# A change to a kernel

A Trainium2 kernel in raw Bass. Each change is traced through the code before it is run; then its result is given, and at the end why.

## The inputs

From the reference program:

~~~python
kernel_name = 'mk_hybrid_d1_jaxref_r8_9f1d19'
~~~

The reference program's inputs, by name, type and shape:

~~~text
L0_attn_a_x: float32 [4, 512, 256]
L0_attn_a_Wq: float32 [256, 256]
L0_attn_a_bq: float32 [256]
L0_attn_a_Wk: float32 [256, 256]
L0_attn_a_bk: float32 [256]
L0_attn_a_Wv: float32 [256, 256]
L0_attn_a_bv: float32 [256]
L0_attn_a_Wo: float32 [256, 256]
L0_attn_a_bo: float32 [256]
L0_attn_b_Wv: float32 [256, 256]
L0_attn_b_Wg: float32 [256, 256]
L0_attn_b_bg: float32 [256]
L0_attn_b_Wq: float32 [256, 256]
L0_attn_b_bq: float32 [256]
L0_attn_b_Wo: float32 [256, 256]
L0_ffn_W1: float32 [1024, 256]
L0_ffn_W2: float32 [256, 1024]
L0_ffn_W3: float32 [1024, 256]
~~~

## The kernel

This version passes the check below. Parts that the changes do not touch are left out, as marked.

~~~python
from contextlib import ExitStack
import concourse.bass as bass
from concourse import mybir
F32 = mybir.dt.float32
F32R = mybir.dt.float32r
ALU = mybir.AluOpType
ACT = mybir.ActivationFunctionType
AX = mybir.AxisListType
P = 128
BATCH, SEQ, D = 4, 512, 256
HEADS, HD = 16, 16
HID = 1024
TT = SEQ // P
KD = D // P
GROUPS = 4
GH = HEADS // GROUPS
PAIRS = HEADS // 2
FT = HID // P
STEPS = PAIRS * TT
LEAD = 13
LAST_GROUP = BATCH * GROUPS
TAIL = 2 * (STEPS * BATCH - LEAD)
TAIL_BANKS = (2, 4, 5, 3, 0, 1)
LN_AT = (30, 0)
QK_AT = ((2, 4), (6, 8), (10, 12), (14, 16))
OUT_AT = ((18,), (22, 24))
V_AT = ((20,), (26, 28))
MAX_AT = 5
NORM_AT = (24, 19, 19)
STAT_AT = (18, 12, 12)
PLACE_AT = 29
SPLIT_AT = STEPS - LEAD
HALF = 64
KROWS, MROW = 3 * HD, 3 * HD
ROW_OF = ((0, 0, 1), (0, 1, 0))
LAG = 2
DMA = 16
EPS = 1e-5
DECAY = 0.95
HAD_AT = (4, 5, 6, 8)
FILL = 384
MSCALE = float((1.0 - DECAY) ** 0.5)
QI, KI = 0, 1
QDMAS = 6 * DMA
def build(nc, x, wq, wk, wv, wo, bqk_d, bv, bo, mv_, mg, mq, bgq_d, mo, w1, w2, w3, ident_d, had_d, out):
    ctx = ExitStack()
    with ctx:
        def sb(name, shape, dt=F32):
            return ctx.enter_context(nc.sbuf_tensor(name, shape, dt))
        def sem(name):
            return ctx.enter_context(nc.semaphore(name))
        X = sb("X", [P, BATCH * TT, D])
        XNs = sb("XNs", [P, TT, D])
        xf = sb("xf", [P, KD, SEQ])
        xTh = sb("xTh", [P, 2, KD, SEQ], F32R)
        xTl = sb("xTl", [P, 2, KD, SEQ], F32R)
        ring = sb("ring", [P, 2, 2, PAIRS, SEQ], F32R)
        PR = sb("PR", [P, 8, SEQ])
# ... lines 59 to 63 left out
        OT = sb("OT", [P, SEQ // 32, 32])
        OTn = sb("OTn", [P, SEQ // 32, 32])
        AOf = sb("AOf", [P, SEQ])
        AOh = sb("AOh", [P, 4, SEQ], F32R)
        AOl = sb("AOl", [P, 4, SEQ], F32R)
# ... lines 69 to 72 left out
        W2h = sb("W2h", [P, FT, D], F32R)
        W2l = sb("W2l", [P, FT, D], F32R)
# ... lines 75 to 92 left out
        PS = ctx.enter_context(nc.psum_tensor("PS", [P, 8, SEQ], F32))
        KQ0, QK0 = 0, 3
        QK_BANK, V_BANK, HAD_BANK = (2, 6, 7, 0), (1, 2), (0, 1, 2, 6)
        OB, MB = PS[:, 6, :], PS[:, 7, :]
        def kq_bank(j):
            return KQ0 + j % 3 if j < TAIL else TAIL_BANKS[(j - TAIL) % 6]
        wscr = nc.dram_tensor("weight_scratch", [3, P, KD * HID], F32, kind="Internal").ap()
        W_UP, W_LIN, W_MEM = range(3)
        def parts(slot):
            v = ring[:, :, :, :, :].rearrange("p u q a n -> p (u q a n)")
            n = KD * HID
            return v[:, 2 * slot * n:(2 * slot + 1) * n], v[:, (2 * slot + 1) * n:(2 * slot + 2) * n]
        def quarter(slot, i):
            return tuple(v[:, i * SEQ:(i + 1) * SEQ] for v in parts(slot))
# ... lines 107 to 115 left out
        bst_done, mom_done, veps_done, rstd_done, xns_ready, lnT_ready, x_f, x_hi, x_lo = (
            sem(n) for n in ("bst_done", "mom_done", "veps_done", "rstd_done", "xns_ready", "lnT_ready", "x_f", "x_hi",
                             "x_lo"))
# ... lines 119 to 123 left out
        st_ready, exp_done, av_done, ot_done, rec_done, otn_done, aof_ready, aoh_done, aol_done, wo_ready, x_done = (
            sem(n) for n in ("st_ready", "exp_done", "av_done", "ot_done", "rec_done", "otn_done", "aof_ready",
                             "aoh_done", "aol_done", "wo_ready", "x_done"))
        scr_w = [sem(f"scr_w{g}") for g in range(3)]
        w_in = [sem(f"w_in{g}") for g in range(3)]
        lhi_done, llo_done, mem_hi, mem_lo = (sem(n) for n in ("lhi_done", "llo_done", "mem_hi", "mem_lo"))
        g_ready, u_ready, sg_done, hf_done, hh_done, hl_done, y_ready = (
            sem(n) for n in ("g_ready", "u_ready", "sg_done", "hf_done", "hh_done", "hl_done", "y_ready"))
# ... lines 132 to 134 left out
        out_done = sem("out_done")
        def rows(qk, n_part, blk):
            return [slice(HALF * blk + i, HALF * blk + KROWS, 3) for i, p in enumerate(ROW_OF[qk]) if p == n_part]
        def by_half(v, raw):
            if raw:
                return v.rearrange("p (c k b) -> p c b k", b=2, k=HALF)
            return v.rearrange("p k (c n) -> p (k c) n", n=P).rearrange("p c (b k) -> p c b k", b=2)
        def split_tile(b, n, part):
            t, more = ((qh, AOh), (ql, AOl))[part]
            return more[:, n % 2, :] if b == 0 and n > 1 else t[:, n % 2, :]
        def ring_rows(b, n, part):
            mt, qk = n // 2, n % 2
            return [(ring[r, b % 2, qk, 4 * mt:4 * mt + 4, :].bitcast(F32),
                     split_tile(b, n, part)[HALF * blk:HALF * blk + HALF, :].bitcast(F32))
                    for blk in range(2) for r in rows(qk, part, blk)]
        def hadamard_part(j):
            return X[:, 2 * TT + 2 * j:2 * TT + 2 * j + 2, :].rearrange("p t n -> p (t n)")
        block = ctx.enter_context(nc.Block())
        @block.sync
        def _(sp):
            xv = x.rearrange("b (t p) d -> b p t d", p=P)
            for t in range(2):
                sp.dma_start(X[:, t, :], xv[0, :, t, :]).then_inc(first_in[t], DMA)
            sp.dma_start(qf[:, 0, :].rearrange("p (k n) -> p k n", k=KD),
                         wq.rearrange("(k p) n -> p k n", p=P)).then_inc(wq_in, DMA)
            sp.dma_start(ident[:, :], ident_d).then_inc(ident_in, DMA)
            sp.dma_start(PR[:, 0:4, :].rearrange("p a (u n) -> p (a u) n", n=D),
                         w2.rearrange("(f p) n -> p f n", p=P)).then_inc(w2_in, DMA)
            sp.dma_start(had[:, :], had_d).then_inc(w2_in, DMA)
            sp.dma_start(X[:, TT:2 * TT, :], xv[1, :, :, :]).then_inc(x_in[1], DMA)
            sp.dma_start(bvt[:, :], bv.partition_broadcast(P)).then_inc(const_in, DMA)
            sp.dma_start(bot[:, :], bo.partition_broadcast(P)).then_inc(const_in, DMA)
            sp.dma_start(bgq[:, :], bgq_d).then_inc(const_in, DMA)
            sp.wait_ge(one_done, 1)
            for u in range(2):
                for blk in range(2):
                    r = HALF * blk + MROW
                    sp.dma_start(ring[r:r + 2, u, KI, :, :].bitcast(F32),
                                 AOf[0:2, :].unsqueeze(1).broadcast_to([2, PAIRS, SEQ])).then_inc(ones_in, DMA)
            def ring_load(b, n):
                for part in range(2):
                    sp.wait_ge((qk_hi, qk_lo)[part], 4 * b + n + 1)
                    for args in ring_rows(b, n, part):
                        sp.dma_start(*args).then_inc(ring_in[n], DMA)
            def max_rows(S):
                b, g = S // GROUPS, S % GROUPS
                sp.wait_ge(mt_ready, S + 1)
                for blk in range(2):
                    r = HALF * blk + MROW
                    sp.dma_start(ring[r:r + 2, b % 2, QI, 2 * g:2 * g + 2, :].bitcast(F32),
                                 mT[16 * blk:16 * blk + 16, :]).then_inc(mrow_in, DMA)
            def weights_in(w):
                sp.wait_ge(scr_w[w], (4 if w == W_MEM else 1) * DMA)
                sp.dma_start(parts(w)[1].bitcast(F32), wscr[w, :, :]).then_inc(w_in[w], DMA)
            def layout(w, j, k, src):
                sp.dma_start(wscr[w, :, j * SEQ:(j + k) * SEQ].rearrange("p (k n) -> p k n", k=KD),
                             src.rearrange("(k p) n -> p k n", p=P)).then_inc(scr_w[w], DMA)
            ring_load(0, 0)
            for n in range(2):
                sp.wait_ge(ring_in[n], QDMAS)
            ring_load(0, 2)
            ring_load(0, 3)
            max_rows(0)
            for b in range(BATCH):
                for s in range(STEPS):
                    if b == 0 and s == 0:
                        layout(W_UP, 0, 4, w1)
                        layout(W_LIN, 0, 4, w3)
                    if b == 0 and s == 9:
                        sp.wait_ge(w2l_done, FT // 2)
                        for c in range(2, BATCH):
                            sp.dma_start(X[:, c * TT:(c + 1) * TT, :], xv[c, :, :, :]).then_inc(x_in[c], DMA)
                    if b == BATCH - 1 and s == 0:
                        sp.wait_ge(st_ready, 2 * STEPS * b)
                        weights_in(W_UP)
                        weights_in(W_LIN)
                    if s % 8 == MAX_AT:
                        S = (STEPS * b + s + LEAD) // 8 - 1
                        if S < LAST_GROUP:
                            max_rows(S)
                    if b == 0 and s == 24:
                        for j, src in enumerate((mv_, mg, mq, mo)):
                            layout(W_MEM, j, 1, src)
                    if b < BATCH - 1:
                        for n in range(4):
                            if s == QK_AT[n][-1] + 2:
                                ring_load(b + 1, n)
            sp.wait_ge(st_ready, 2 * STEPS * BATCH)
            weights_in(W_MEM)
            ov = out.rearrange("b (t p) d -> b p t d", p=P)
            for c in range(BATCH):
                for half in range(2):
                    sp.wait_ge(x_done, 2 * (3 * BATCH + c) + half + 1)
                    sp.dma_start(ov[c, :, 2 * half:2 * half + 2, :], X[:, c * TT + 2 * half:c * TT + 2 * half + 2, :])\
                        .then_inc(out_done, DMA)
            sp.wait_ge(out_done, 2 * DMA * BATCH)
        @block.tensor
        def _(pe):
            def mm(dst, lhsT, rhs, start, stop):
                return nc.tensor.matmul(dst, lhsT, rhs, start=start, stop=stop, skip_group_check=True)
            def split_mm(dst, pairs, start=True, stop=True):
                n = 3 * len(pairs)
                ops = [(l, r) for ll, lh, rl, rh in pairs for l, r in ((ll, rh), (lh, rl), (lh, rh))]
                for i, (l, r) in enumerate(ops):
                    last = mm(dst, l, r, start and i == 0, stop and i == n - 1)
                return last
            def ln_transpose(dt, bank):
                for t in range(TT):
                    last = nc.tensor.transpose(bank[:, t * P:(t + 1) * P], XNs[:, t, dt * P:(dt + 1) * P], ident[:, :])
                last.then_inc(lnT_ready, 1)
            def xt(par, kt):
                return xTl[:, par, kt, :], xTh[:, par, kt, :]
            def project_qk(b, n, part, bank=MB):
                w, m = n % 2, n // 2 * P
                ops = [(1, 1, 0), (0, 1, 0), (0, 0, 0), (1, 1, 1), (0, 1, 1), (0, 0, 1)]
                if b == 0:
                    ops = [(1, 1, 0), (0, 1, 0), (1, 1, 1), (0, 1, 1), (0, 0, 0), (0, 0, 1)]
                for i in part:
                    lo, r, kt = ops[i]
                    if n == 0 and lo:
                        pe.wait_ge(x_hi, 2 * b + kt + 1)
                    if n == 0 and not r:
                        pe.wait_ge(x_lo, 2 * b + kt + 1)
                    lhsT = (WAl if lo else WAh)[:, w, kt, m:m + P]
                    last = mm(bank, lhsT, xt(0, kt)[r], i == 0, i == 5)
                if 5 in part:
                    last.then_inc(qk_ready, 1)
            def project_v(b, half, part, bank=MB):
                ops = [(t, kt, l, w) for t in range(2) for kt in range(KD) for l, w in ((0, WAh), (1, WAl), (1, WAh))]
                for i in range(6 * part, 6 * part + 6):
                    t, kt, l, w = ops[i]
                    tok = (2 * half + t) * P
                    last = mm(bank[:, t * D:(t + 1) * D], xt(0, kt)[l][:, tok:tok + P], w[:, 2, kt, :],
                              i % 6 == 0, i % 6 == 5)
                if part == 1:
                    last.then_inc(v_ready, 1)
            def out_projection(half, part, bank=MB):
                for t in range(2):
                    ts = slice((2 * half + t) * P, (2 * half + t + 1) * P)
                    last = split_mm(bank[:, t * D:(t + 1) * D],
                                    [(AOl[:, 2 + part, ts], AOh[:, 2 + part, ts], WOl[:, part, :], WOh[:, part, :])],
                                    part == 0 and t == 0, part == 1)
                if part == 1:
                    last.then_inc(wo_ready, 1)
            def score_qk(U, h):
                b, p, t = U // STEPS, U % STEPS // TT, U % TT
                i, blk = 2 * U + h, 1 - h
                r = HALF * blk
                mm(PS[:, QK0 + i % 3, :], ring[r:r + KROWS, b % 2, QI, p, t * P:(t + 1) * P],
                   ring[r:r + KROWS, b % 2, KI, p, :], True, True).then_inc(s1_ready, 1)
            def score_kq(K, h):
                b, S, i = K // STEPS, K // 8, K % 8
                kt, p = i // 2, 2 * (S % GROUPS) + i % 2
                j, r = 2 * K + h, HALF * h
                mm(PS[:, kq_bank(j), :], ring[r:r + MROW + 2, b % 2, KI, p, kt * P:(kt + 1) * P],
                   ring[r:r + MROW + 2, b % 2, QI, p, :], True, True).then_inc(st_ready, 1)
            def wait_qk(U, h):
                if U % 16 == 0 and h == 0:
                    b, mt = U // STEPS, U % STEPS // 16
                    pe.wait_ge(ring_in[2 * mt], QDMAS * (b + 1))
                    pe.wait_ge(ring_in[2 * mt + 1], QDMAS * (b + 1))
                if 2 * U + h >= 3:
                    pe.wait_ge(max_done, 2 * U + h - 2)
            def wait_kq(K, h):
                if K % 8 == 0 and h == 0:
                    pe.wait_ge(mrow_in, 2 * DMA * (K // 8 + 1))
                if K == 0 and h == 0:
                    pe.wait_ge(ones_in, 4 * DMA)
                j = 2 * K + h
                if TAIL < j < TAIL + 4:
                    pe.wait_ge(max_done, 2 * STEPS * BATCH - 3 + j - TAIL)
                elif j > TAIL:
                    pe.wait_ge(exp_done, j - 5)
                elif j >= 3:
                    pe.wait_ge(exp_done, j - 2)
            def weigh_values(a):
                S, kt = a // 4, a % 4
                g = S % GROUPS
                pe.wait_ge(exp_done, 4 * a + 4)
                if kt == 0:
                    pe.wait_ge(vp_ready, S + 1)
                    if S:
                        pe.wait_ge(ot_done, S)
                for j in range(GH):
                    last = mm(OB[32 * j:32 * j + 32, :], Vp[:, kt, GH * g + j, :], PR[:, (4 * a + j) % 8, :],
                              kt == 0, kt == TT - 1)
                last.then_inc(av_done, 1)
            def keep_busy(count, bank, n):
                for _ in range(count):
                    mm(bank[:, 0:n], AOf[:, 0:P], AOf[:, 0:n], True, True)
# ... lines 325 to 351 left out
            for U in range(LEAD):
# ... lines 353 to 358 left out
                if U in HAD_AT:
                    j = HAD_AT.index(U)
                    mm(PS[:, HAD_BANK[j], :], had[:, :], PR[:, 4 + j, :], True, True).then_inc(had_ready, 1)
                elif U < 8:
                    keep_busy(1, MB, FILL)
                elif U == LEAD - 2:
                    pe.wait_ge(xns_ready, 1)
                    pe.wait_ge(mt_ready, 1)
                    ln_transpose(0, MB)
                else:
                    pe.wait_ge(w2h_done, 3)
                    keep_busy(1, PS[:, 2, :], FILL)
                if U == 8:
                    pe.wait_ge(ml_done, 1)
                    nc.tensor.transpose(MB[0:32, 0:P], ms[:, :, :, :].rearrange("p a b k -> p (a b k)"), ident[:, :])\
                        .then_inc(mps_ready, 1)
            pe.wait_ge(w2h_done, FT // 2)
            def shared_bank(K, b, s):
                more, turned = b < BATCH - 1, K + LEAD
# ... lines 378 to 384 left out
                if s % 8 == MAX_AT:
                    S = turned // 8 - 1
                    if S < LAST_GROUP:
# ... lines 388 to 397 left out
                        elif s // 8 == 2:
                            pe.wait_ge(x_done, 2 * b - 1)
                        elif more:
                            pe.wait_ge(v_copied, 2 * (b + 2))
                        nc.tensor.transpose(MB[0:32, 0:P], ms[:, :, :, :].rearrange("p a b k -> p (a b k)"),
                                            ident[:, :]).then_inc(mps_ready, 1)
                for n in range(4):
                    if s in QK_AT[n] and more:
                        if s == QK_AT[n][0]:
                            if n == 0:
                                pe.wait_ge(x_f, 2 * (b + 1))
                            elif n == 2:
                                pe.wait_ge(qk_f, 4 * b + 2)
                            else:
                                pe.wait_ge(mt_ready, turned // 8)
                        i = 3 * QK_AT[n].index(s)
                        project_qk(b + 1, n, range(i, i + 3))
                if s == OUT_AT[0][0] and b:
                    pe.wait_ge(aol_done, 2 * b)
                    if more:
                        pe.wait_ge(qk_f, 4 * b + 4)
                    else:
                        pe.wait_ge(mt_ready, turned // 8)
                    for part in range(2):
                        out_projection(0, part)
                if s in OUT_AT[1] and b:
                    if s == OUT_AT[1][0]:
                        pe.wait_ge(mt_ready, turned // 8)
                    out_projection(1, OUT_AT[1].index(s))
                if s == V_AT[0][0] and more:
                    if b:
                        pe.wait_ge(x_done, 2 * b - 1)
                    else:
                        pe.wait_ge(qk_f, 4)
                    for part in range(2):
                        project_v(b + 1, 0, part)
                if s in V_AT[1] and more:
                    if s == V_AT[1][0] and b:
                        pe.wait_ge(x_done, 2 * b)
                    elif s == V_AT[1][0]:
                        pe.wait_ge(mt_ready, turned // 8)
                    project_v(b + 1, 1, V_AT[1].index(s))
            for K in range(STEPS * BATCH):
                b, s = K // STEPS, K % STEPS
                for h in range(2):
                    wait_kq(K, h)
                    if K + LEAD < STEPS * BATCH:
                        wait_qk(K + LEAD, h)
                    score_kq(K, h)
                    if K + LEAD < STEPS * BATCH:
                        score_qk(K + LEAD, h)
                shared_bank(K, b, s)
                if K % 2 and K >= 3:
                    weigh_values((K - 3) // 2)
            weigh_values(STEPS * BATCH // 2 - 1)
            def attention_out():
                pe.wait_ge(aol_done, 2 * BATCH)
                for half in range(2):
                    for part in range(2):
                        out_projection(half, part, PS[:, 6 + half, :])
            def ffn_chunk(n, f0, par, last, left=None, left_at=0):
                w1h, w1l = (v.rearrange("p (k n) -> p k n", k=KD) for v in parts(W_UP))
                w3h, w3l = (v.rearrange("p (k n) -> p k n", k=KD) for v in parts(W_LIN))
                def down(f):
                    if f == 0:
                        pe.wait_ge(x_done, 2 * (n + BATCH) - 2 * (n == 0))
                    pe.wait_ge(hl_done, FT * f0 + f + 1)
                    for t in range(TT):
                        ts = slice(t * P, (t + 1) * P)
                        last_ = split_mm(PS[:, 4 + t // 2, t % 2 * D:(t % 2 + 1) * D],
                                         [(AOl[:, f % 4, ts], AOh[:, f % 4, ts], W2l[:, f, :], W2h[:, f, :])],
                                         f == 0 and t % 2 == 0, f == FT - 1)
                        if f == FT - 1 and t % 2:
                            last_.then_inc(y_ready, 1)
                pe.wait_ge(x_hi, 2 * (n + BATCH + 1))
                for f in range(FT):
                    fs = slice(f * P, (f + 1) * P)
                    if FT * f0 + f >= 2:
                        pe.wait_ge(hf_done, FT * f0 + f - 1)
                    banks = ((f % 2, w1l, w1h, g_ready), (2 + f % 2, w3l, w3h, u_ready))
                    if f == 0:
                        for bank, wl, wh, ready in banks:
                            for k in range(KD):
                                mm(PS[:, bank, :], wl[:, k, fs], xTh[:, par, k, :], k == 0, False)
                                mm(PS[:, bank, :], wh[:, k, fs], xTh[:, par, k, :], False, False)
                        for k in range(KD):
                            pe.wait_ge(x_lo, 2 * (n + BATCH) + k + 1)
                            for bank, wl, wh, ready in banks:
                                last_ = mm(PS[:, bank, :], wh[:, k, fs], xTl[:, par, k, :], False, k == KD - 1)
                                if k == KD - 1:
                                    last_.then_inc(ready, 1)
                    for bank, wl, wh, ready in banks[:2 if f else 0]:
                        split_mm(PS[:, bank, :], [(wl[:, k, fs], wh[:, k, fs]) + xt(par, k) for k in range(KD)])\
                            .then_inc(ready, 1)
                    if left and f == left_at:
                        left()
                    if f >= LAG:
                        down(f - LAG)
                    if f == 4 and not last:
                        pe.wait_ge(xns_ready, n + BATCH + 1)
                        if n == 0:
                            pe.wait_ge(x_done, 2 * BATCH)
                        ln_transpose(0, PS[:, 6, :])
                        ln_transpose(1, PS[:, 7, :])
                for f in range(FT - LAG, FT):
                    down(f)
            def memory_phase():
                wh, wl = (v.rearrange("p (w k n) -> p w k n", w=4, k=KD) for v in parts(W_MEM))
                tiles = ((1, bg_ready), (0, bv_ready), (2, bq_ready))
                def products(par, m, w, x_lo_part, x_hi_part, ready=None):
                    ms_ = slice(m * P, (m + 1) * P)
                    ops = [(wt[:, w, k, ms_], xTh[:, par, k, :]) for k in range(KD) for wt in (wl, wh)] * x_hi_part
                    ops += [(wh[:, w, k, ms_], xTl[:, par, k, :]) for k in range(KD)] * x_lo_part
                    for i, (l, r) in enumerate(ops):
                        last = mm(PS[:, 3 * m + w, :], l, r, i == 0 and x_hi_part, i == len(ops) - 1 and x_lo_part)
                    if ready:
                        last.then_inc(ready, 1)
                def load_out(c, m):
                    pe.wait_ge(ll_done, KD * c + m + 1)
                    for t in range(TT):
                        ts = slice(t * P, (t + 1) * P)
                        last = split_mm(PS[:, 6 + t // 2, t % 2 * D:(t % 2 + 1) * D],
                                        [(AOl[:, m, ts], AOh[:, m, ts], wl[:, 3, m, :], wh[:, 3, m, :])],
                                        m == 0 and t % 2 == 0, m == KD - 1)
                        if m == KD - 1 and t % 2:
                            last.then_inc(y_ready, 1)
                pe.wait_ge(x_lo, 2 * (2 * BATCH + 1))
                for w, ready in tiles:
                    products(0, 0, w, True, True, ready)
                pe.wait_ge(x_done, 4 * BATCH)
                for c in range(BATCH):
                    n = BATCH + c
                    for w, ready in tiles:
                        if w == 2:
                            pe.wait_ge(xns_ready, n + BATCH + 1)
                            for dt in range(KD):
                                ln_transpose(dt, PS[:, 6 + dt, :])
                        products(c % 2, 1, w, True, True, ready)
                    pe.wait_ge(x_f, 2 * (n + BATCH + 1))
                    load_out(c, 0)
                    if c < BATCH - 1:
                        pe.wait_ge(x_hi, 2 * (n + BATCH + 2))
                        for w, _ in tiles:
                            products(1 - c % 2, 0, w, False, True)
                        load_out(c, 1)
                        pe.wait_ge(x_lo, 2 * (n + BATCH + 2))
                        for w, ready in tiles:
                            products(1 - c % 2, 0, w, True, False, ready)
                return lambda: load_out(BATCH - 1, 1)
            pe.wait_ge(llo_done, 8)
            pe.wait_ge(w2l_done, FT // 2)
            pe.wait_ge(max_done, 2 * STEPS * BATCH)
            for c in range(BATCH):
                ffn_chunk(c, c, c % 2, False, attention_out if c == 0 else None, 1)
            pe.wait_ge(mem_lo, 4)
            last_load_out = memory_phase()
            for c in range(BATCH):
                ffn_chunk(2 * BATCH + c, BATCH + c, c % 2, c == BATCH - 1, last_load_out if c == 0 else None)
        @block.scalar
        def _(act):
            def hi(dst, src, scale=1.0):
                return nc.scalar.activation(dst, src, ACT.Copy, scale=scale)
            def ln_evacuate(L, dt, bank):
                act.wait_ge(lnT_ready, 2 * L + dt + 1)
                act.wait_ge(x_lo, 2 * L - 1 + dt)
                hi(xf[:, dt, :], bank).then_inc(x_f, 1)
            def ln_hi(L, dt, par):
                act.wait_ge(x_f, 2 * (L - 1) + dt + 1)
                hi(xTh[:, par, dt, :], xf[:, dt, :]).then_inc(x_hi, 1)
            def qk_evacuate(b, n):
                act.wait_ge(qk_ready, 4 * b + n + 1)
                act.wait_ge(qk_lo, 4 * b + n - 1)
                nc.scalar.activation(qf[:, n % 2, :], MB, ACT.Identity, bias=bqk[:, n:n + 1]).then_inc(qk_f, 1)
            def qk_split(b, n):
                act.wait_ge(qk_f, 4 * (b - 1) + n + 1)
                act.wait_ge(ring_in[(n + 2) % 4], QDMAS * (b + (n > 1)))
                hi(qh[:, n % 2, :], qf[:, n % 2, :]).then_inc(qk_hi, 1)
            def v_evacuate(b, half, bank=MB):
                act.wait_ge(v_ready, 2 * b + half + 1)
                if b:
                    act.wait_ge(vp_ready, 4 * b)
                hi(vst[:, 2 * half:2 * half + 2, :].rearrange("p t n -> p (t n)"), bank).then_inc(v_copied, 1)
            def max_evacuate(S):
                act.wait_ge(mps_ready, S + 1)
                if S:
                    act.wait_ge(mrow_in, 2 * DMA * S)
                hi(mT[:, :], MB[0:32, 0:P]).then_inc(mt_ready, 1)
# ... lines 585 to 594 left out
            for i in range(2):
                act.wait_ge((wq_in, wk_in)[i], DMA)
                hi(by_half(WAh[:, i, :, :], False), by_half(qf[:, i, :], True)).then_inc(whi_done, 1)
            act.wait_ge(wv_in, DMA)
            hi(WAh[:, 2, :, :].rearrange("p k n -> p (k n)"), xf[:, 0, :]).then_inc(whi_done, 1)
            for dt in range(KD):
                act.wait_ge(lnT_ready, dt + 1)
                hi(xTh[:, 0, dt, :], PS[:, dt, :]).then_inc(x_hi, 1)
            act.wait_ge(bias_in, 2 * DMA)
            for n in range(4):
# ... lines 605 to 607 left out
                if n == 1:
                    for part, ready in ((0, qk_hi), (1, qk_lo)):
                        act.wait_ge(ready, 2)
                        for args in ring_rows(0, 1, part):
                            act.dma_start(*args).then_inc(ring_in[1], DMA)
# ... lines 613 to 633 left out
            for K in range(STEPS * BATCH):
                b, s = K // STEPS, K % STEPS
                for blk in range(2):
# ... lines 637 to 640 left out
                    nc.scalar.activation(PR[:, j % 8, :], PS[:, kq_bank(j), :], ACT.Exp, scale=HD ** -0.5)\
                        .then_inc(exp_done, 1)
                if s == LN_AT[0] and b < BATCH - 1:
                    ln_evacuate(b + 2, 0, MB)
# ... lines 645 to 659 left out
                if s == 5 and b:
                    act.wait_ge(aof_ready, 2 * b)
                    hi(AOh[:, 3, :], AOf[:, :]).then_inc(aoh_done, 1)
                if s == OUT_AT[1][-1] + 2:
                    act.wait_ge(aof_ready, 2 * b + 1)
                    if b:
                        act.wait_ge(wo_ready, 2 * b)
                    hi(AOh[:, 2, :], AOf[:, :]).then_inc(aoh_done, 1)
                if b < BATCH - 1:
                    for n in range(4):
                        if s == QK_AT[n][-1] + 1:
                            qk_split(b + 1, n)
            act.wait_ge(aof_ready, 2 * BATCH)
            hi(AOh[:, 3, :], AOf[:, :]).then_inc(aoh_done, 1)
            def ffn_chunk(n, f0, par, last):
                for f in range(FT):
                    act.wait_ge(g_ready, FT * f0 + f + 1)
                    nc.scalar.activation(PR[:, f % 2, :], PS[:, f % 2, :], ACT.Silu).then_inc(sg_done, 1)
                    act.wait_ge(hf_done, FT * f0 + f + 1)
                    if n == 0 and f == 2:
                        act.wait_ge(wo_ready, 2 * BATCH)
                    hi(AOh[:, f % 4, :], PR[:, 2 + f % 2, :]).then_inc(hh_done, 1)
                    if f == 5 and not last:
                        for dt in range(KD):
                            ln_evacuate(n + BATCH + 1, dt, PS[:, 6 + dt, :])
                            ln_hi(n + BATCH + 1, dt, 1 - par)
            def mem_chunk(n, par):
                c0 = n - BATCH
                def sigmoid(dst, bank, bias, ready, m, done):
                    act.wait_ge(ready, KD * c0 + m + 1)
                    nc.scalar.activation(dst, bank, ACT.Sigmoid, bias=bias).then_inc(done, 1)
                def gate(m):
                    sigmoid(PR[:, m, :], PS[:, 3 * m + 1, :], bgq[:, m:m + 1], bg_ready, m, bsg_done)
                def query(m):
                    sigmoid(PR[:, 2 + m, :], PS[:, 3 * m + 2, :], bgq[:, 2 + m:3 + m], bq_ready, m, bsq_done)
                def load_hi(m):
                    act.wait_ge(load_done, KD * c0 + m + 1)
                    hi(AOh[:, m, :], PR[:, 4 + m, :]).then_inc(lh_done, 1)
                gate(0)
                query(0)
# ... lines 700 to 715 left out
        def _(dve):
            def pause():
                nc.vector.memset(spare[:, :], 0.0)
            def tile_statistics(x_tile, column):
                return nc.vector.bn_stats(bst[:, column, :], X[:, x_tile, :])
            def moments(n0, count, n):
                dve.wait_ge(bst_done, n)
                pause()
                for t in range(count):
                    last = nc.vector.bn_aggr(mom[:, n0 + t, :], bst[:, n0 + t, :])
                last.then_inc(mom_done, 1)
            def statistics(X0, n0, count, n):
                for t in range(count):
                    last = tile_statistics(X0 + t, n0 + t)
                last.then_inc(bst_done, 1)
                moments(n0, count, n)
            def normalise_tile(x_tile, column, t):
                return nc.vector.tensor_scalar(XNs[:, t, :], X[:, x_tile, :], mom[:, column:column + 1, 0],
                                               rstd[:, column:column + 1], ALU.subtract, ALU.mult)
            def normalise(X0, n0, L):
                if L:
                    dve.wait_ge(lnT_ready, 2 * L)
                for t in range(TT):
                    last = normalise_tile(X0 + t, n0 + t, t)
                last.then_inc(xns_ready, 1)
            def lo(dst, src, h):
                return nc.vector.tensor_tensor(dst, src, h.bitcast(F32), ALU.subtract)
            def row_max(U, h):
                S, p, t = U // 8, U // TT % 2, U % TT
                i, blk = 2 * U + h, 1 - h
                dve.wait_ge(s1_ready, i + 1)
                if U % 8 == 0 and h == 0 and S >= 2:
                    dve.wait_ge(ml_done, S - 1)
                nc.vector.tensor_reduce(mxr[:, S % 2, blk, TT * p + t:TT * p + t + 1], PS[:, QK0 + i % 3, :], AX.X,
                                        ALU.max, negate=True).then_inc(max_done, 1)
            nc.vector.memset(AOf[:, :], 1.0).then_inc(one_done, 1)
            nc.vector.memset(OTn[:, :, :], 0.0).then_inc(zero_done, 1)
            nc.vector.memset(decay[:, :], DECAY)
            for t in range(TT):
# ... lines 755 to 765 left out
            for dt in range(KD):
                dve.wait_ge(x_hi, dt + 1)
                lo(xTl[:, 0, dt, :], PS[:, dt, :], xTh[:, 0, dt, :]).then_inc(x_lo, 1)
            dve.wait_ge(whi_done, 3)
            lo(WAl[:, 2, :, :].rearrange("p k n -> p (k n)"), xf[:, 0, :],
# ... lines 771 to 783 left out
            def transpose_out(S):
                dve.wait_ge(av_done, 4 * S + 4)
                if S:
                    dve.wait_ge(otn_done, S)
                else:
                    dve.wait_ge(wol_done, 1)
                nc.vector.transpose(OT[:, :, :].rearrange("p a c -> p (a c)"), OB).then_inc(ot_done, 1)
            def reciprocal_sum(S):
                dve.wait_ge(ot_done, S + 1)
                nc.vector.reciprocal(rec[:, :], OT[:, :, HD]).then_inc(rec_done, 1)
            def transpose_back(S):
                dve.wait_ge(otn_done, S + 1)
                if S > 1:
                    dve.wait_ge(aol_done, S // 2)
                nc.vector.transpose(AOf[:, :], OTn[:, :, :].rearrange("p a c -> p (a c)")).then_inc(aof_ready, 1)
            def add_attention(b, half, bank=MB):
                dve.wait_ge(wo_ready, 2 * b + half + 1)
                dve.wait_ge(bo_added, b + 1)
                v = X[:, TT * b + 2 * half:TT * b + 2 * half + 2, :].rearrange("p t n -> p (t n)")
                nc.vector.tensor_tensor(v, v, bank, ALU.add).then_inc(x_done, 1)
            def w_split_hi(w, i):
                if i == 0:
                    dve.wait_ge(w_in[w], DMA)
                h, raw = quarter(w, i)
                nc.vector.tensor_copy(h, raw.bitcast(F32)).then_inc(lhi_done, 1)
            for K in range(STEPS * BATCH):
                b, s = K // STEPS, K % STEPS
                for h in range(2):
                    if K + LEAD < STEPS * BATCH:
                        row_max(K + LEAD, h)
                    if b and h == 0:
# ... lines 815 to 817 left out
                S = K // 8 - 1
# ... lines 819 to 826 left out
                        transpose_back(S)
                if b < BATCH - 1 and STAT_AT[b] <= s < STAT_AT[b] + 4:
                    t, c = s - STAT_AT[b], (b + 2) % BATCH
                    if t == 0 and c:
                        dve.wait_ge(x_in[c], DMA)
                    elif t == 0:
                        dve.wait_ge(x_done, 2)
                    done = tile_statistics(TT * c + t, TT * c + t)
                    if t == 3:
                        done.then_inc(bst_done, 1)
                if b < BATCH - 1 and s == STAT_AT[b] + 4:
                    moments(TT * ((b + 2) % BATCH), TT, b + 3)
                if b == BATCH - 1 and SPLIT_AT <= s < SPLIT_AT + 8:
                    w_split_hi((s - SPLIT_AT) // 4, (s - SPLIT_AT) % 4)
            S = LAST_GROUP - 1
            transpose_out(S)
            reciprocal_sum(S)
            transpose_back(S)
            def prepare(n, X0):
                statistics(X0, 0, TT, n + 6)
            def ffn_chunk(n, f0, c4, X0, last, split_mem=False, prepared=False):
                for f in range(FT):
                    dve.wait_ge(u_ready, FT * f0 + f + 1)
                    dve.wait_ge(sg_done, FT * f0 + f + 1)
                    nc.vector.tensor_tensor(PR[:, 2 + f % 2, :], PR[:, f % 2, :], PS[:, 2 + f % 2, :], ALU.mult)\
                        .then_inc(hf_done, 1)
                    dve.wait_ge(hh_done, FT * f0 + f + 1)
                    lo(AOl[:, f % 4, :], PR[:, 2 + f % 2, :], AOh[:, f % 4, :]).then_inc(hl_done, 1)
                    if f == 1 and n == 0:
                        for half in range(2):
                            add_attention(BATCH - 1, half, PS[:, 6 + half, :])
                    if f == 1 and not last and not prepared:
                        dve.wait_ge(x_done, 2 * (n + BATCH) - 2 * (n == 0))
                        pause()
                        prepare(n, X0)
                    if f == 3 and not last:
                        dve.wait_ge(rstd_done, n + 6)
                        normalise(X0, 0, n + BATCH + 1)
                    if split_mem and f == 5:
                        dve.wait_ge(w_in[W_MEM], DMA)
                        h, raw = quarter(W_MEM, n)
                        nc.vector.tensor_copy(h, raw.bitcast(F32)).then_inc(mem_hi, 1)
                    if split_mem and f == 6:
                        dve.wait_ge(mem_hi, n + 1)
                        lo(raw, raw.bitcast(F32), h).then_inc(mem_lo, 1)
                add_output(n, c4, 4)
            def add_output(n, c4, bank):
                for half in range(2):
                    dve.wait_ge(y_ready, 2 * n + half + 1)
                    v = X[:, c4 + 2 * half:c4 + 2 * half + 2, :].rearrange("p t n -> p (t n)")
                    nc.vector.tensor_tensor(v, v, PS[:, bank + half, :], ALU.add).then_inc(x_done, 1)
            def mem_chunk(n, c4, X0, X1):
                c0 = n - BATCH
                for m in range(KD):
                    dve.wait_ge(bsg_done, KD * c0 + m + 1)
                    dve.wait_ge(bv_ready, KD * c0 + m + 1)
                    store, mem = PR[:, 4 + m, :], PR[:, 6 + m, :]
                    nc.vector.scalar_tensor_tensor(store, PS[:, 3 * m, :], MSCALE, PR[:, m, :], ALU.mult, ALU.mult)\
                        .then_inc(bst2_done, 1)
                    dve.wait_ge(bst2_done, KD * c0 + m + 1)
                    nc.vector.tensor_tensor_scan(mem, decay[:, 0:1].broadcast_to([P, SEQ]), store, 0.0, ALU.mult, ALU.add)\
                        .then_inc(scan_done, 1)
                    if m == 0:
                        dve.wait_ge(rstd_done, n + 6)
                        normalise(X0, 0, n + BATCH + 1)
                    dve.wait_ge(scan_done, KD * c0 + m + 1)
                    dve.wait_ge(bsq_done, KD * c0 + m + 1)
                    nc.vector.scalar_tensor_tensor(store, mem, MSCALE, PR[:, 2 + m, :], ALU.mult, ALU.mult)\
                        .then_inc(load_done, 1)
                    dve.wait_ge(lh_done, KD * c0 + m + 1)
                    lo(AOl[:, m, :], store, AOh[:, m, :]).then_inc(ll_done, 1)
                    if m:
                        dve.wait_ge(x_done, 2 * (n + BATCH))
                        pause()
                        prepare(n + 1, X1)
                add_output(n, c4, 6)
            for c in range(BATCH):
                ffn_chunk(c, c, TT * c, TT * ((c + 1) % BATCH), False, True)
            dve.wait_ge(x_done, 4 * BATCH)
            prepare(BATCH, TT)
            for c in range(BATCH):
                mem_chunk(BATCH + c, TT * c, TT * ((c + 1) % BATCH), TT * ((c + 2) % BATCH))
            for c in range(BATCH):
                ffn_chunk(2 * BATCH + c, BATCH + c, TT * c, TT * ((c + 1) % BATCH), c == BATCH - 1, False, c == 0)
        @block.gpsimd
        def _(pool):
            def reciprocal_deviation(n0, count, n):
                pool.wait_ge(mom_done, n)
                nc.gpsimd.tensor_tensor(veps[:, n0:n0 + count], mom[:, n0:n0 + count, 1], eps[:, n0:n0 + count], ALU.add)\
                    .then_inc(veps_done, 1)
                pool.wait_ge(veps_done, n)
                nc.gpsimd.tensor_tensor(rstd[:, n0:n0 + count], veps[:, n0:n0 + count], mhalf[:, n0:n0 + count], ALU.pow)\
                    .then_inc(rstd_done, 1)
            def lo(dst, src, h):
                return nc.gpsimd.tensor_tensor(dst, src, h.bitcast(F32), ALU.subtract)
            def normalise_tile(x_tile, column, t):
                return nc.gpsimd.tensor_scalar(XNs[:, t, :], X[:, x_tile, :], mom[:, column:column + 1, 0],
                                               rstd[:, column:column + 1], ALU.subtract, ALU.mult)
            def x_lo_part(L, dt, par):
                pool.wait_ge(x_hi, 2 * L + dt + 1)
                lo(xTl[:, par, dt, :], xf[:, dt, :], xTh[:, par, dt, :]).then_inc(x_lo, 1)
            def qk_lo_part(b, n):
                pool.wait_ge(qk_hi, 4 * b + n + 1)
                lo(ql[:, n % 2, :], qf[:, n % 2, :], qh[:, n % 2, :]).then_inc(qk_lo, 1)
            def split_max(S):
                pool.wait_ge(max_done, 16 * (S + 1))
                if S:
                    pool.wait_ge(mps_ready, S)
                m = mxr[:, S % 2, :, :]
                nc.gpsimd.tensor_copy(ms[:, :, 0, :].bitcast(F32R), m).then_inc(mh_done, 1)
                pool.wait_ge(mh_done, S + 1)
                nc.gpsimd.tensor_tensor(ms[:, :, 1, :].bitcast(F32R), m, ms[:, :, 0, :], ALU.subtract).then_inc(ml_done, 1)
            def place_values(b, g):
                pool.wait_ge(v_copied, 2 * b + 2)
                if b:
                    pool.wait_ge(av_done, 16 * b + 4 * g - 12)
                cs = slice(g * GH * HD, (g + 1) * GH * HD)
                nc.gpsimd.tensor_tensor(Vp[:, :, GH * g:GH * (g + 1), 0:HD],
                                        vst[:, :, cs].rearrange("p t (h c) -> p t h c", c=HD),
                                        bvt[:, cs].rearrange("p (h c) -> p h c", c=HD).unsqueeze(1)
                                        .broadcast_to([P, TT, GH, HD]), ALU.add).then_inc(vp_ready, 1)
            def divide(S):
                pool.wait_ge(rec_done, S + 1)
                if S > 1 and S % 2 == 0:
                    pool.wait_ge(aof_ready, S // 2)
                c = HD * (S % 2)
                nc.gpsimd.tensor_tensor(OTn[:, :, c:c + HD], OT[:, :, 0:HD],
                                        rec[:, :].unsqueeze(2).broadcast_to([P, SEQ // 32, HD]), ALU.mult)\
                    .then_inc(otn_done, 1)
            def output_lo(n):
                pool.wait_ge(aoh_done, n)
                lo(AOl[:, 2 + (n - 1) % 2, :], AOf[:, :], AOh[:, 2 + (n - 1) % 2, :]).then_inc(aol_done, 1)
            def add_bo(b):
                pool.wait_ge(*((xns_ready, b) if b else (first_xns, TT)))
                v = X[:, TT * b:TT * (b + 1), :]
                nc.gpsimd.tensor_tensor(v, v, bot[:, :].unsqueeze(1).broadcast_to([P, TT, D]), ALU.add).then_inc(bo_added, 1)
            nc.gpsimd.memset(mhalf[:, :], -0.5)
            nc.gpsimd.memset(eps[:, :], EPS).then_inc(pool_init, 1)
# ... lines 965 to 969 left out
            for st in range(3):
# ... lines 971 to 977 left out
                nc.gpsimd.tensor_tensor(dst[:, :, 0, :], src[:, :, 0, :], src[:, :, 1, :], ALU.add)
                nc.gpsimd.tensor_tensor(dst[:, :, 1, :], src[:, :, 0, :], src[:, :, 1, :], ALU.subtract).then_inc(fly_done, 1)
            pool.wait_ge(const_in, 3 * DMA)
            pool.wait_ge(vone_done, 1)
# ... lines 982 to 994 left out
            for K in range(STEPS * BATCH):
# ... lines 996 to 1016 left out
                if b == 0 and 4 <= s < 4 + FT // 2:
                    j = s - 4
                    pool.wait_ge(w2h_done, j + 1)
                    lo(W2l[:, 2 * j:2 * j + 2, :].rearrange("p f n -> p (f n)"), hadamard_part(j),
                       W2h[:, 2 * j:2 * j + 2, :].rearrange("p f n -> p (f n)")).then_inc(w2l_done, 1)
                if b < BATCH - 1 and s == STAT_AT[b] + 5:
                    reciprocal_deviation(TT * ((b + 2) % BATCH), TT, b + 3)
# ... lines 1024 to 1033 left out
                if b == BATCH - 1 and SPLIT_AT <= s < SPLIT_AT + 8:
                    n = s - SPLIT_AT
                    pool.wait_ge(lhi_done, n + 1)
                    h, raw = quarter(n // 4, n % 4)
                    lo(raw, raw.bitcast(F32), h).then_inc(llo_done, 1)
            divide(LAST_GROUP - 1)
            output_lo(2 * BATCH)
            def prepare(n, par):
                reciprocal_deviation(0, TT, n + 6)
                for dt in range(KD):
                    x_lo_part(n + BATCH + 1, dt, 1 - par)
            for n in range(3 * BATCH - 1):
                prepare(n, n % 2)
def kernel(**inputs):
# ... lines 1048 to 1068 left out
    args = {k: nc.dram_tensor(f"in_{k}", v.shape, mb.dt.from_np(v.dtype), kind="ExternalInput").ap()
            for k, v in arrays.items()}
    args["out"] = nc.dram_tensor("out_0", [BATCH, SEQ, D], F32, kind="ExternalOutput").ap()
# ... lines 1072 to 1075 left out
~~~

## The check

Each version is built for the chip and then run in the instruction-level simulator with its race detector on. The run must end, and the outputs must be finite and agree with the reference within bounds. A version can fail by a data race, a semaphore race, a deadlock, NaN or inf, wrong values, a read of memory that it has not written, or a refusal by the build. The simulator fills memory that was never written with NaN and refuses most reads of bytes that still belong to an earlier tile. The race detector takes semaphore waits and drains, with what follows from them, as order. Queue order serves between TensorE's matmuls and transposes, except in the row-tile case below; on another engine it does not order a compute instruction's write after an earlier compute instruction's read, whatever the distance. It also counts as data races, when nothing orders them, two engines on one PSUM bank and 32-partition quadrant, reads included; two matmuls from different row tiles of one tiling mode into one bank and quadrant; and two Pool instructions in which different Q7 cores both read or both write the same 16 partitions, the cores being counted from each operand's start partition. A wait on an engine's compute instruction covers its earlier compute instructions. Most reads of SBUF or PSUM bytes last written under another tensor's name are refused, padding included.

## Change 1, to the kernel above

~~~diff
--- before.py
+++ after.py
@@ -223,11 +223,11 @@
             weights_in(W_MEM)
             ov = out.rearrange("b (t p) d -> b p t d", p=P)
             for c in range(BATCH):
-                for half in range(2):
-                    sp.wait_ge(x_done, 2 * (3 * BATCH + c) + half + 1)
-                    sp.dma_start(ov[c, :, 2 * half:2 * half + 2, :], X[:, c * TT + 2 * half:c * TT + 2 * half + 2, :])\
-                        .then_inc(out_done, DMA)
-            sp.wait_ge(out_done, 2 * DMA * BATCH)
+                n = 1 if c == BATCH - 1 else 2
+                for t in range(0, TT, n):
+                    sp.wait_ge(x_done, 2 * (3 * BATCH + c) + t // n + 1)
+                    sp.dma_start(ov[c, :, t:t + n, :], X[:, c * TT + t:c * TT + t + n, :]).then_inc(out_done, DMA)
+            sp.wait_ge(out_done, (2 * BATCH + 2) * DMA)
         @block.tensor
         def _(pe):
             def mm(dst, lhsT, rhs, start, stop):
@@ -449,6 +449,15 @@
                 shared_bank(K, b, s)
                 if K % 2 and K >= 3:
                     weigh_values((K - 3) // 2)
+            def ffn_begin():
+                w1h, w1l = (v.rearrange("p (k n) -> p k n", k=KD) for v in parts(W_UP))
+                pe.wait_ge(llo_done, 4)
+                pe.wait_ge(x_hi, 2 * (BATCH + 1))
+                pe.wait_ge(exp_done, 2 * STEPS * BATCH - 3)
+                for k in range(KD):
+                    mm(PS[:, 0, :], w1l[:, k, 0:P], xTh[:, 0, k, :], k == 0, False)
+                    mm(PS[:, 0, :], w1h[:, k, 0:P], xTh[:, 0, k, :], False, False)
+            ffn_begin()
             weigh_values(STEPS * BATCH // 2 - 1)
             def attention_out():
                 pe.wait_ge(aol_done, 2 * BATCH)
@@ -464,10 +473,11 @@
                     pe.wait_ge(hl_done, FT * f0 + f + 1)
                     for t in range(TT):
                         ts = slice(t * P, (t + 1) * P)
-                        last_ = split_mm(PS[:, 4 + t // 2, t % 2 * D:(t % 2 + 1) * D],
-                                         [(AOl[:, f % 4, ts], AOh[:, f % 4, ts], W2l[:, f, :], W2h[:, f, :])],
-                                         f == 0 and t % 2 == 0, f == FT - 1)
-                        if f == FT - 1 and t % 2:
+                        dst, first = (PS[:, 4 + t, 0:D], True) if last else \
+                            (PS[:, 4 + t // 2, t % 2 * D:(t % 2 + 1) * D], t % 2 == 0)
+                        last_ = split_mm(dst, [(AOl[:, f % 4, ts], AOh[:, f % 4, ts], W2l[:, f, :], W2h[:, f, :])],
+                                         f == 0 and first, f == FT - 1)
+                        if f == FT - 1 and (last or t % 2):
                             last_.then_inc(y_ready, 1)
                 pe.wait_ge(x_hi, 2 * (n + BATCH + 1))
                 for f in range(FT):
@@ -476,7 +486,7 @@
                         pe.wait_ge(hf_done, FT * f0 + f - 1)
                     banks = ((f % 2, w1l, w1h, g_ready), (2 + f % 2, w3l, w3h, u_ready))
                     if f == 0:
-                        for bank, wl, wh, ready in banks:
+                        for bank, wl, wh, ready in banks[n == 0:]:
                             for k in range(KD):
                                 mm(PS[:, bank, :], wl[:, k, fs], xTh[:, par, k, :], k == 0, False)
                                 mm(PS[:, bank, :], wh[:, k, fs], xTh[:, par, k, :], False, False)
@@ -869,7 +879,13 @@
                     if split_mem and f == 6:
                         dve.wait_ge(mem_hi, n + 1)
                         lo(raw, raw.bitcast(F32), h).then_inc(mem_lo, 1)
-                add_output(n, c4, 4)
+                if last:
+                    for t in range(TT):
+                        dve.wait_ge(y_ready, 2 * n + t + 1)
+                        nc.vector.tensor_tensor(X[:, c4 + t, :], X[:, c4 + t, :],
+                                                PS[:, 4 + t, 0:D], ALU.add).then_inc(x_done, 1)
+                else:
+                    add_output(n, c4, 4)
             def add_output(n, c4, bank):
                 for half in range(2):
                     dve.wait_ge(y_ready, 2 * n + half + 1)
~~~

### Trace

1. The diff by hunk.
   - Sync: the output stores. Batch 3 is stored in four single-tile DMAs instead of two; `x_done` thresholds and the `out_done` total change.
   - Tensor: new `ffn_begin()` between the K loop and `weigh_values(63)`; reads `parts(W_UP)` and `xTh[:, 0]`, writes bank 0, waits on `llo_done`, `x_hi`, `exp_done`.
   - Tensor `down`: when `last`, outputs go to `PS[:, 4 + t, 0:D]` (banks 4 to 7), with one `y_ready` per t.
   - Tensor f == 0: `banks[n == 0:]` skips the W_UP products for n = 0.
   - Vector: the last chunk adds tile by tile, four `x_done` increments.

2. Sync counts. `x_done` gets 8 from attention and 2 per chunk, so chunk 8 starts from 8 + 2*8 = 24. For c = 0, n = 2, t = 0, 2: thresholds 24 + t//2 + 1 = 25, 26. For c = 2: 29, 30. For c = 3, n = 1: 30 + t + 1 = 31, 32, 33, 34. Chunks 8 to 10 bring the count to 30, and the last chunk's four increments bring it to 34, so tile t is stored after its own add. The DMA total is 3*2 + 4 = 10; `(2 * BATCH + 2) * DMA` is 160 = 10*16. The final wait asks for the full sum. Shapes are [128, 1, 256] on both sides. Closed.

3. Is bank 0 free when `ffn_begin` writes it? STEPS = 32, TAIL = 2*(128 - 13) = 230. The last j values are 252 (22 % 6 = 4, bank 0), 253 (bank 1), 254 (bank 2), 255 (25 % 6 = 1, bank 4). `pe.wait_ge(exp_done, 2 * STEPS * BATCH - 3)` is 253, which is the exp of j = 252, since exp j raises the count to j + 1. The only remaining exps read banks 1, 2 and 4. `row_max` reads banks 3 to 5, MB is bank 7, and OB is bank 6. Thus no other engine is in bank 0. The preceding score into bank 0 used a 64-row tile, but its exp has completed before the new matmul starts, so no overlap remains there either.

4. Are the operands written? Slot 0 of `parts` is ring floats 0 to 4095, within u = 0 (8192 floats), which held batch 2; batch 3 scores use u = 1, from 8192. `weights_in(W_UP)` waits for `st_ready` 192, the end of batch 2. Pool's n = 0..3 handle quarters 0..3 of slot 0, each after `pool.wait_ge(lhi_done, n + 1)`. So `llo_done` 4 means all of W_UP's high and low parts are done; `llo_done` 8 is needed only for W_LIN, and that wait stays before `ffn_chunk`. `x_hi` 10 equals `2 * (n + BATCH + 1)` with n = 0, the wait `ffn_chunk` itself uses: both halves of LN 4, par 0.

5. Can these waits deadlock, since `weigh_values(63)` now stands behind them? The loop's last call is K = 127, a = 62, so `av_done` reaches 63 beforehand. `exp` of j = 252 reuses PR slot 252 % 8 = 4, last used by j = 244, read by a = 61, already issued. The exact ACT wait is in left-out lines, but a = 63 itself needs `exp_done` 256, so exps 252 to 255 cannot depend on a = 63.
   `llo_done` 4 comes from K = 96 + 19..22 = 115..118, in the loops of vector and gpsimd; the work that needs `av_done` 64, `transpose_out(15)`, comes after vector's loop, and `divide(15)` after gpsimd's. On ACT the first printed wait that needs S = 15 is `aof_ready, 2 * BATCH`, after its loop. The `ln_hi` call for LN 4 is in left-out lines; the printed post-loop chunk code starts with LN 5, so LN 4 is produced earlier. No cycle appears.

6. Accumulation in bank 0. The first `ffn_begin` matmul has start = True, the other three False. Between it and `ffn_chunk` only `weigh_values(63)` runs, in bank 6. The Trainium skill's PSUM page says a first_mm clears bits over the bank holding its output, only that bank; bank 0's bits therefore survive. In chunk 0, `banks[True:]` leaves only bank 2 for the first products, with start there. Then `mm(PS[:, bank, :], wh[:, k, fs], xTl[:, par, k, :], False, k == KD - 1)` runs over both banks and closes both. For n = 1..3 and 8..11 the slice is `banks[0:]`, everything. No product is missing or doubled. Bank 2's last reader is exp 254; `weigh_values(63)` waits for `exp_done` 256 and still precedes it.

7. Last chunk's banks (n = 11, f0 = 7). The `last` in `down` is the parameter of `ffn_chunk`; only `last_` is assigned there. Banks 4 and 5: `down(0)` waits for `x_done` 2*15 = 30, all of chunk 10's adds. Banks 6 and 7: the latest writer is chunk 10's `ln_transpose`, read by `ln_evacuate(15, dt)`. Chunk 11 begins with `pe.wait_ge(x_hi, 32)`, and `ln_hi(15, 1)` itself waits for `x_f` 2*14 + 2 = 30, or more exactly `2 * (L - 1) + dt + 1` = 30 for LN 15. That count covers both evacuations. In chunk 11, `not last` suppresses new transposes, and `left` is passed only for c = 0. So banks 6 and 7 are free.

8. Start flags and reads there. For every t `first` is True, so f = 0 starts a single group per bank; f = 1..7 accumulate; f = 7 stops. Each group uses `PS[:, 4 + t, 0:D]`, 256 columns, within a bank. Could vector read a bank while the tensor engine still writes it? After t = 0's f = 7 increment, the remaining matmuls target banks 5, 6, 7; bank 4 is left alone. The same holds for each t.

9. `y_ready`: chunks 0 to 10, memory chunks included, give 22. Vector waits for 2*11 + t + 1 = 23, 24, 25, 26, and the tensor engine now increments for all four t. Vector's `last` is true for the same chunk, c == 3 of the second loop. The add has one PSUM input, legal by the PSUM page; shapes are [128, 256] throughout. Tiles 12..15 are disjoint, and LN 15's earlier reads of them precede `x_hi` 32 and so `y_ready`.

10. Weighing. No fault is left standing. The riskiest new access is the early write of bank 0, closed by `exp_done` 253 against bank 0's last score j = 252; next come banks 6 and 7 in the last chunk, closed by `x_hi` 32. Left-out ACT lines leave a small uncertainty. The forecast is that the version passes.

Verdict before the run: it passes the check (chance of passing: 93 in 100).

### Result

The version passed the check. It also gave the right result on a Trainium2 chip.

## Why change 1 passed

A near version failed with a data race:

~~~text
PsumBankConflict: PSUM bank conflict (core 0): DVE READ(PS) and the earlier PE WRITE(PS) both use PSUM bank 4, partitions 0-31, and nothing orders them: the earlier instruction is PE instruction #2998 and engine DVE is only synchronized with PE instructions through #2995.
Prior Instruction I-4225 :  PE Matmult out=[dt.float32@PS_set+2304:[[4096, 128], [1, 256]]] in=[dt.float32r@W2h_set+1792:[[2048, 128], [1, 256]], dt.float32r@AOh_set+1664:[[2048, 128], [1, 128]]] start_tensor_calc=False stop_tensor_calc=True tile_size=(128, 128) tile_position=(0, 0)  update:S[y_ready]++1
[cut]
~~~

From that version to this one:

~~~diff
--- before.py
+++ after.py
@@ -474,7 +474,8 @@
                     for t in range(TT):
                         ts = slice(t * P, (t + 1) * P)
-                        last_ = split_mm(PS[:, 4 + t // 2, t % 2 * D:(t % 2 + 1) * D],
-                                         [(AOl[:, f % 4, ts], AOh[:, f % 4, ts], W2l[:, f, :], W2h[:, f, :])],
-                                         f == 0 and t % 2 == 0, f == FT - 1)
+                        dst, first = (PS[:, 4 + t, 0:D], True) if last else \
+                            (PS[:, 4 + t // 2, t % 2 * D:(t % 2 + 1) * D], t % 2 == 0)
+                        last_ = split_mm(dst, [(AOl[:, f % 4, ts], AOh[:, f % 4, ts], W2l[:, f, :], W2h[:, f, :])],
+                                         f == 0 and first, f == FT - 1)
                         if f == FT - 1 and (last or t % 2):
                             last_.then_inc(y_ready, 1)
@@ -883,5 +884,5 @@
                         dve.wait_ge(y_ready, 2 * n + t + 1)
                         nc.vector.tensor_tensor(X[:, c4 + t, :], X[:, c4 + t, :],
-                                                PS[:, 4 + t // 2, t % 2 * D:(t % 2 + 1) * D], ALU.add).then_inc(x_done, 1)
+                                                PS[:, 4 + t, 0:D], ALU.add).then_inc(x_done, 1)
                 else:
                     add_output(n, c4, 4)
~~~

The last chunk now signals `y_ready` after every tile, so the Vector engine adds tile 0 while the tensor engine still writes tiles 1 to 3. The place most easily broken is the bank of those writes. `dst, first = (PS[:, 4 + t, 0:D], True) if last else \` gives each tile its own bank, 4 to 7, and the add reads `PS[:, 4 + t, 0:D]`.

The near version kept `PS[:, 4 + t // 2, t % 2 * D:(t % 2 + 1) * D]` with the per-tile signal. Its message names a write at `PS_set+2304`, which is 4*512 + 256: tile 1's half of bank 4. `W2h_set+1792` is 7*256, so f = 7; `AOh_set+1664` is 3*512 + 128, so t = 1. The read was ordered only through #2995, which three matmuls per tile put at tile 0's last (likely), while #2998 ends tile 1.

The deciding rule is the check's, matching the message: two engines on one bank and quadrant need order, even at disjoint columns. The Trainium skill's PSUM page says the same of the chip. The other chunks keep two tiles in one bank, protected by signalling only at `t % 2` before `add_output` reads.

Banks 6 and 7 are free because `pe.wait_ge(x_hi, 2 * (n + BATCH + 1))` asks for 32, which follows both LN 15 evacuations.

The trace in hindsight. Step 8 decided it: it asked whether Vector could read a bank still being written, and closed that with one bank per tile. Step 7 supplied the free banks. Recounts agree: `x_done` 24 before chunk 8 and 34 at the end, ten stores for 160, `y_ready` 23 to 26, and j = 252 in bank 0. Step 10 ranked the early bank 0 write first and banks 6 and 7 next, and did not list the bank that two tiles would share; lines of the code closed all three. Step 5 rested partly on left-out ACT lines for the exp wait and for LN 4's `ln_hi`; the passing run settles that no cycle arises there, and the chip run gave the right result.

To carry over. When a completion signal is made finer, from two output tiles to one, check that the remaining writes leave the PSUM bank the reader now enters early; disjoint columns of one bank do not separate two engines.
